# A change to a kernel

A Trainium2 kernel in Tile for eight cores. Each change is traced through the code before it is run; then its result is given, and at the end why.

## The inputs

From the reference program:

~~~python
kernel_name = 'mk_conv_attn_hybrid_d2_conv_nchw512_r4_dbc99f'
~~~

The reference program's inputs, by name, type and shape, before any split over the cores:

~~~text
x: bfloat16 [16, 128, 28, 28]
L0_conv_dw_w: bfloat16 [128, 1, 3, 3]
L0_conv_dw_b: bfloat16 [128]
L0_conv_bn1_g: bfloat16 [128]
L0_conv_bn1_b: bfloat16 [128]
L0_conv_bn1_m: bfloat16 [128]
L0_conv_bn1_v: bfloat16 [128]
L0_conv_pw_w: bfloat16 [128, 128, 1, 1]
L0_conv_pw_b: bfloat16 [128]
L0_conv_bn2_g: bfloat16 [128]
L0_conv_bn2_b: bfloat16 [128]
L0_conv_bn2_m: bfloat16 [128]
L0_conv_bn2_v: bfloat16 [128]
L1_attn_Wq: bfloat16 [128, 128]
L1_attn_Wk: bfloat16 [128, 128]
L1_attn_Wv: bfloat16 [128, 128]
L1_ffn_Wr: bfloat16 [128, 8]
L1_ffn_W1: bfloat16 [8, 128, 512]
L1_ffn_b1: bfloat16 [8, 512]
L1_ffn_W2: bfloat16 [8, 512, 128]
L1_ffn_b2: bfloat16 [8, 128]
~~~

## The kernel

This version passes the check below.

~~~python
from concourse import mybir
DT = mybir.dt
BF = DT.bfloat16
F32 = DT.float32
F16 = DT.float16
ALU = mybir.AluOpType
ACTF = mybir.ActivationFunctionType
AX = mybir.AxisListType
NB = 2
S = 784
H = 392
C = 98
NC = 4
E = 8
O2 = 512 - H
def input_shard_spec():
    return {"x": (("core_a", "core_b", "hbm"), None, None, None)}
def kernel(tc, ins, outs):
    nc = tc.nc
    out = outs[0]
    with (
        tc.sbuf_pool(name="const", bufs=1) as cp,
        tc.sbuf_pool(name="work", bufs=2) as wp,
        tc.sbuf_pool(name="hid", bufs=4) as hp,
        tc.psum_pool(name="ph", bufs=2) as pph,
        tc.psum_pool(name="pf", bufs=3) as ppf,
        tc.psum_pool(name="py", bufs=1) as ppy,
    ):
        nc.scalar.preload_act_table(ACTF.Gelu)
        xs = [cp.tile([128, S], BF, name=f"xb{b}") for b in range(NB)]
        dww = cp.tile([128, 9], BF, name="dww")
        vec = cp.tile([128, 10], BF, name="vec")
        names = ["dw_b", "bn1_g", "bn1_b", "bn1_m", "bn1_v", "pw_b", "bn2_g", "bn2_b", "bn2_m", "bn2_v"]
        pww = cp.tile([128, 128], BF, name="pww")
        wqkv = cp.tile([128, 3, 128], BF, name="wqkv")
        wr = cp.tile([128, E], BF, name="wr")
        w1 = cp.tile([128, E, 512], BF, name="w1")
        w2 = cp.tile([128, E, 512], BF, name="w2")
        b1p = cp.tile([128, 512], BF, name="b1p")
        b2p = cp.tile([128, 128], BF, name="b2p")
        def ldvec(eng, i):
            eng.dma_start(out=vec[:, i : i + 1], in_=ins["L0_conv_" + names[i]][:].unsqueeze(1))
        nc.sync.dma_start(out=xs[0][:], in_=ins["x"][0].rearrange("c h w -> c (h w)"))
        nc.scalar.dma_start(out=dww[:], in_=ins["L0_conv_dw_w"][:].rearrange("c o h w -> c (o h w)"))
        nc.sync.dma_start(out=xs[1][:], in_=ins["x"][1].rearrange("c h w -> c (h w)"))
        for i in (4, 1, 0):
            ldvec(nc.sync, i)
        for i in (3, 2):
            ldvec(nc.scalar, i)
        nc.scalar.dma_start(out=pww[:], in_=ins["L0_conv_pw_w"][:].rearrange("o c h w -> o (c h w)"))
        def eye(name, dt, diag, rest):
            t = cp.tile([128, 128], dt, name=name)
            nc.gpsimd.memset(t[:], rest)
            nc.gpsimd.affine_select(
                out=t[:], in_=t[:], pattern=[[-1, 128]], compare_op=ALU.not_equal, fill=diag, base=0, channel_multiplier=1
            )
            return t
        ident = eye("ident", BF, 1.0, 0.0)
        gm = cp.tile([128, 32, 4], F32, name="gm")
        nc.gpsimd.memset(gm[:], 0.25)
        nc.gpsimd.affine_select(
            out=gm[:], in_=gm[:], pattern=[[-4, 32], [0, 4]], compare_op=ALU.is_ge, fill=0.0, base=0, channel_multiplier=1
        )
        nc.gpsimd.affine_select(
            out=gm[:], in_=gm[:], pattern=[[4, 32], [0, 4]], compare_op=ALU.is_ge, fill=0.0, base=3, channel_multiplier=-1
        )
        mhalf = cp.tile([128, 8], F32, name="mhalf")
        nc.gpsimd.memset(mhalf[:], -0.5)
        phalf = cp.tile([128, 8], F32, name="phalf")
        nc.gpsimd.memset(phalf[:], 0.5)
        for i in (8, 9, 6, 5, 7):
            ldvec(nc.gpsimd, i)
        nc.gpsimd.memset(b1p[:], 0.0)
        nc.gpsimd.memset(b2p[:], 0.0)
        cen = eye("cen", BF, 127.0 / 128.0, -1.0 / 128.0)
        cen16 = eye("cen16", F16, 127.0 / 128.0, -1.0 / 128.0)
        jn = cp.tile([128, 1], BF, name="jn")
        nc.gpsimd.memset(jn[:], 1.0 / 128.0)
        sel = cp.tile([128, E, 128], BF, name="sel")
        nc.gpsimd.memset(sel[:], 0.0)
        nc.gpsimd.affine_select(
            out=sel[:], in_=sel[:], pattern=[[-1, E], [0, 128]], compare_op=ALU.not_equal, fill=1.0 / 128.0, base=0,
            channel_multiplier=1,
        )
        msk = cp.tile([C, 3, 4, C], BF, name="msk")
        nc.gpsimd.memset(msk[:], 1.0)
        for k, q in ((0, 0), (1, 0), (1, 3), (2, 0)):
            nc.gpsimd.affine_select(
                out=msk[:, k, q, :], in_=msk[:, k, q, :], pattern=[[1, C]], compare_op=ALU.is_ge, fill=0.0, base=0,
                channel_multiplier=-1,
            )
        gpads = []
        for u in range(4):
            gp_ = cp.tile([C, NC, 128], BF, name=f"gpad{u}")
            nc.gpsimd.memset(gp_[:], 0.0)
            gpads.append(gp_)
        for i, n in enumerate(["Wq", "Wk", "Wv"]):
            nc.sync.dma_start(out=wqkv[:, i, :], in_=ins["L1_attn_" + n][:, :])
        nc.sync.dma_start(out=b1p[:E, :], in_=ins["L1_ffn_b1"][:, :])
        for q in range(4):
            nc.sync.dma_start(out=w1[:, 2 * q : 2 * q + 2, :], in_=ins["L1_ffn_W1"][2 * q : 2 * q + 2].rearrange("e d h -> d e h"))
        nc.sync.dma_start(out=wr[:], in_=ins["L1_ffn_Wr"][:, :])
        nc.sync.dma_start(out=b2p[:E, :], in_=ins["L1_ffn_b2"][:, :])
        for q in range(4):
            nc.sync.dma_start(
                out=w2[:, 2 * q : 2 * q + 2, :],
                in_=ins["L1_ffn_W2"][2 * q : 2 * q + 2].rearrange("e (p c) d -> p e (c d)", c=4),
            )
        def power(o, i, ex):
            nc.gpsimd.tensor_tensor(o, i, ex[: i.shape[0], : i.shape[1]], op=ALU.pow)
        def halves(ps):
            return [ps[:, O2:512], ps[:, 512 : 512 + H]]
        def hs_(t, h):
            return t[:, h * H : (h + 1) * H]
        dwf = cp.tile([128, 9], F32, name="dwf")
        nc.vector.tensor_copy(dwf[:], dww[:])
        dg = cp.tile([128, 9, 128], BF, name="dg")
        taps = [4, 0, 1, 2, 3, 5, 6, 7, 8]
        for t in taps:
            nc.vector.tensor_scalar(dg[:, t, :], ident[:], dwf[:, t : t + 1], None, op0=ALU.mult)
        nws = cp.tile([128, 1], F32, name="nws")
        nc.vector.tensor_reduce(nws[:], dwf[:], axis=AX.X, op=ALU.add, negate=True)
        vf = cp.tile([128, 10], F32, name="vf")
        sc = cp.tile([128, 2], F32, name="sc")
        bi = cp.tile([128, 2], F32, name="bi")
        def fold_bn(k):
            o = 5 * k
            nc.vector.tensor_copy(vf[:, o : o + 5], vec[:, o : o + 5])
            ve = cp.tile([128, 1], F32, name=f"ve{k}")
            nc.vector.tensor_scalar(ve[:], vf[:, o + 4 : o + 5], 1e-5, None, op0=ALU.add)
            rs = cp.tile([128, 1], F32, name=f"rs{k}")
            power(rs[:], ve[:], mhalf)
            dlt = cp.tile([128, 1], F32, name=f"dl{k}")
            nc.vector.tensor_sub(dlt[:], vf[:, o : o + 1], vf[:, o + 3 : o + 4])
            nc.vector.tensor_mul(sc[:, k : k + 1], rs[:], vf[:, o + 1 : o + 2])
            nc.vector.scalar_tensor_tensor(
                out=bi[:, k : k + 1], in0=dlt[:], scalar=sc[:, k : k + 1], in1=vf[:, o + 2 : o + 3], op0=ALU.mult, op1=ALU.add
            )
        pwt = cp.tile([128, 128], BF, name="pwt")
        wqk = cp.tile([128, 2, 128], BF, name="wqk")
        wv = cp.tile([128, 128], BF, name="wv")
        wrc = cp.tile([128, E], F16, name="wrc")
        w1f = cp.tile([128, E, 512], F16, name="w1f")
        def prep_pw():
            ps = ppf.tile([128, 512], F32, name="f")
            tp = ps[:].bitcast(BF)
            nc.tensor.transpose(tp[:, 0:128], pww[:], ident[:])
            nc.vector.tensor_copy(pwt[:], tp[:, 0:128])
        def prep_qkv():
            ps = ppf.tile([128, 512], F32, name="f")
            tp = ps[:].bitcast(BF)
            for i in range(3):
                nc.tensor.transpose(tp[:, 128 * i : 128 * (i + 1)], wqkv[:, i, :], ident[:])
            nc.vector.tensor_scalar(wqk[:], tp[:, 0:256].rearrange("p (a b) -> p a b", a=2), 4.0, None, op0=ALU.mult)
            nc.vector.tensor_copy(wv[:], tp[:, 256:384])
        def prep_w1(q):
            ps = pph.tile([128, 1024], F32, name="h")
            for k in range(2):
                o = ps[:, 512 * k : 512 * (k + 1)]
                nc.tensor.matmul(o, lhsT=cen[:], rhs=w1[:, 2 * q + k, :], start=True, stop=False)
                nc.tensor.matmul(o, lhsT=sel[:, 2 * q + k, :], rhs=b1p[:], start=False, stop=True)
            o_ = w1f[:, 2 * q : 2 * q + 2, :].rearrange("p a b -> p (a b)")
            if q % 2 == 0:
                nc.scalar.activation(o_, ps[:], ACTF.Identity)
            else:
                nc.vector.tensor_copy(o_, ps[:])
        def prep_wr():
            ps = ppf.tile([128, 512], F32, name="f")
            nc.tensor.matmul(ps[:, 0:E], lhsT=cen[:], rhs=wr[:], start=True, stop=True)
            nc.vector.tensor_copy(wrc[:], ps[:, 0:E])
        xps = [cp.tile([128, S], F16, name=f"xp{b}") for b in range(NB)]
        def stage_a(b):
            xb = xs[b]
            x3 = xb[:].rearrange("p (h w) -> p h w", h=28)
            st = wp.tile([128, 2, 6], F32, name="st")
            for h in range(2):
                nc.vector.bn_stats(st[:, h, :], hs_(xb, h))
            mv = wp.tile([128, 2], F32, name="mv")
            nc.vector.bn_aggr(mv[:], st[:].rearrange("p a b -> p (a b)"))
            nc.vector.scalar_tensor_tensor(
                out=mv[:, 1:2], in0=mv[:, 0:1], scalar=mv[:, 0:1], in1=mv[:, 1:2], op0=ALU.mult, op1=ALU.add
            )
            psc = pph.tile([128, 1024], F32, name="h")
            o3 = [o.rearrange("p (a b) -> p a b", a=14) for o in halves(psc)]
            for hf in range(2):
                for t in taps:
                    dy, dx = divmod(t, 3)
                    r0, r1 = max(14 * hf, 1 - dy), min(14 * hf + 14, 29 - dy)
                    c0, c1 = max(0, 1 - dx), min(28, 29 - dx)
                    nc.tensor.matmul(
                        o3[hf][:, r0 - 14 * hf : r1 - 14 * hf, c0:c1],
                        lhsT=dg[:, t, :],
                        rhs=x3[:, r0 + dy - 1 : r1 + dy - 1, c0 + dx - 1 : c1 + dx - 1],
                        start=(t == 4),
                        stop=False,
                        skip_group_check=True,
                    )
            yield
            psg = ppf.tile([128, 512], F32, name="f")
            nc.tensor.matmul(psg[:, 0:2], lhsT=gm[:].rearrange("p a b -> p (a b)"), rhs=mv[:], start=True, stop=True)
            gs = wp.tile([128, 4], F32, name="gs")
            nc.vector.tensor_copy(gs[:, 0:2], psg[:, 0:2])
            mb = wp.tile([128, 1], BF, name="mb")
            nc.vector.tensor_copy(mb[:], psg[:, 0:1])
            nc.vector.scalar_tensor_tensor(
                out=gs[:, 2:3], in0=gs[:, 0:1], scalar=gs[:, 0:1], in1=gs[:, 1:2], op0=ALU.mult, op1=ALU.subtract
            )
            nc.vector.tensor_scalar(gs[:, 3:4], gs[:, 2:3], -1.0, 1e-5, op0=ALU.mult, op1=ALU.add)
            rstd = wp.tile([128, 1], F32, name="rstd")
            power(rstd[:], gs[:, 3:4], mhalf)
            if b == 0:
                fold_bn(0)
            for hf in range(2):
                todo = []
                r = 0 if hf == 0 else 13
                for dx in range(3):
                    todo.append(((0 if hf == 0 else 6) + dx, o3[hf][:, r, :], 28))
                for side in range(2):
                    cc = 0 if side == 0 else 27
                    for dy in range(3):
                        a, z = 0, 14
                        if hf == 0 and dy == 0:
                            a = 1
                        if hf == 1 and dy == 2:
                            z = 13
                        todo.append((3 * dy + 2 * side, o3[hf][:, a:z, cc], z - a))
                for k, (t, o, n) in enumerate(todo):
                    nc.tensor.matmul(
                        o, lhsT=dg[:, t, :], rhs=mb[:, 0:1].to_broadcast([128, n]), start=False, stop=(k == len(todo) - 1),
                        skip_group_check=True,
                    )
            sb = wp.tile([128, 3], F32, name="sb")
            nc.vector.tensor_mul(sb[:, 0:1], rstd[:], sc[:, 0:1])
            nc.vector.tensor_mul(sb[:, 1:2], gs[:, 0:1], nws[:])
            nc.vector.scalar_tensor_tensor(
                out=sb[:, 2:3], in0=sb[:, 1:2], scalar=sb[:, 0:1], in1=bi[:, 0:1], op0=ALU.mult, op1=ALU.add
            )
            yield
            h1 = wp.tile([128, S], BF, name="h1")
            am = wp.tile([128, 8], F32, name="am")
            for hf, o in enumerate(halves(psc)):
                nc.scalar.activation(hs_(h1, hf), o, ACTF.Relu, bias=sb[:, 2:3], scale=sb[:, 0:1])
                nc.vector.tensor_reduce(am[:, hf : hf + 1], hs_(h1, hf), axis=AX.X, op=ALU.max)
            nc.vector.tensor_scalar(am[:, 2:3], am[:, 0:1], am[:, 1:2], 4.0, op0=ALU.max, op1=ALU.is_ge)
            if b == 0:
                prep_pw()
            pwm = wp.tile([128, 128], BF, name="pwm")
            nc.vector.tensor_scalar(pwm[:], pwt[:], am[:, 2:3], None, op0=ALU.mult)
            yield
            if b == 0:
                fold_bn(1)
            psp = pph.tile([128, 1024], F32, name="h")
            h2 = wp.tile([128, S], F32, name="h2")
            for hf, o in enumerate(halves(psp)):
                nc.tensor.matmul(o, lhsT=pwm[:], rhs=hs_(h1, hf), start=True, stop=True)
                nc.scalar.activation(hs_(h2, hf), o, ACTF.Relu, bias=bi[:, 1:2], scale=sc[:, 1:2])
                nc.vector.tensor_reduce(am[:, 4 + hf : 5 + hf], hs_(h2, hf), axis=AX.X, op=ALU.max)
            nc.vector.tensor_scalar(am[:, 6:7], am[:, 4:5], am[:, 5:6], 0.001, op0=ALU.max, op1=ALU.is_ge)
            yield
            for hf in range(2):
                nc.vector.scalar_tensor_tensor(
                    out=hs_(xps[b], hf), in0=hs_(h2, hf), scalar=am[:, 6:7], in1=hs_(xb, hf), op0=ALU.mult, op1=ALU.add
                )
            yield
        sks = [cp.tile([128, S], BF, name=f"sk{b}") for b in range(NB)]
        svs = [cp.tile([C, 2 * NC, 128], BF, name=f"sv{b}") for b in range(NB)]
        units = {}
        def bcast_rows(ps, col):
            for j in range(NC):
                nc.tensor.matmul(
                    ps[:, j * C : (j + 1) * C], lhsT=col[:, j : j + 1].to_broadcast([C, 128]), rhs=ident[:C, :C],
                    start=True, stop=True,
                )
        def stage_b(b, h):
            u = 2 * b + h
            xp = hs_(xps[b], h)
            sk, sv = sks[b], svs[b]
            f = lambda: ppf.tile([128, 512], F32, name="f")
            ps1 = f()
            nc.tensor.matmul(ps1[:, :H], lhsT=cen16[:], rhs=xp, start=True, stop=True)
            sq = wp.tile([128, H], BF, name="sq")
            nc.scalar.activation(sq[:], ps1[:, :H], ACTF.Square)
            xc = wp.tile([128, H], F16, name="xc")
            nc.vector.tensor_copy(xc[:], ps1[:, :H])
            yield
            ps2 = f()
            for j in range(NC):
                nc.tensor.matmul(ps2[:C, j : j + 1], lhsT=sq[:, j * C : (j + 1) * C], rhs=jn[:], start=True, stop=True)
            sd = wp.tile([C, 3, NC], F32, name="sd")
            nc.vector.tensor_scalar(sd[:, 0, :], ps2[:C, 0:NC], 1e-5, None, op0=ALU.add)
            power(sd[:, 1, :], sd[:, 0, :], phalf)
            stb = wp.tile([C, NC], BF, name="stb")
            nc.vector.tensor_copy(stb[:], sd[:, 1, :])
            nc.vector.tensor_scalar(sd[:, 2, :], sd[:, 1, :], 0.3, None, op0=ALU.mult)
            yield
            ps3 = f()
            bcast_rows(ps3, stb)
            std = wp.tile([128, H], F32, name="std")
            nc.scalar.activation(std[:], ps3[:, :H], ACTF.Identity)
            yield
            sqk = wp.tile([128, H], BF, name="sqk")
            for i, o_ in ((1, hs_(sk, h)), (0, sqk[:])):
                ps = f()
                nc.tensor.matmul(ps[:, :H], lhsT=wqk[:, i, :], rhs=xc[:], start=True, stop=True)
                nc.vector.tensor_tensor(o_, ps[:, :H], std[:], op=ALU.is_ge)
                yield
            psv = f()
            for j in range(NC):
                nc.tensor.matmul(psv[:C, j * 128 : (j + 1) * 128], lhsT=xc[:, j * C : (j + 1) * C], rhs=wv[:], start=True, stop=True)
            nc.vector.tensor_tensor(
                sv[:, NC * h : NC * h + NC, :],
                psv[:C, 0 : NC * 128].rearrange("p (a b) -> p a b", a=NC),
                sd[:, 2, :].unsqueeze(2).to_broadcast([C, NC, 128]),
                op=ALU.is_ge,
            )
            yield
            work = []
            if h == 1:
                mf = wp.tile([C, NC, H], BF, name="mf")
                for j in range(NC):
                    ps = f()
                    nc.tensor.matmul(ps[:C, :H], lhsT=sk[:, j * C : (j + 1) * C], rhs=sqk[:], start=True, stop=True)
                    nc.scalar.activation(mf[:, j, :], ps[:C, :H], ACTF.Sign)
                    work.append((j, 0, NC, mf[:, j, :]))
                    if j % 2:
                        yield
            mt = wp.tile([C, 3, 4, C], BF, name="mt")
            for k, parts in enumerate((((0, 0, 4),), ((1, 0, 3), (3, 3, 1)), ((2, 0, 2),))):
                ps = f()
                n = 0
                for j, p, cnt in parts:
                    nc.tensor.matmul(
                        ps[:C, p * C : (p + cnt) * C],
                        lhsT=sk[:, h * H + j * C : h * H + (j + 1) * C],
                        rhs=sqk[:, j * C : (j + cnt) * C],
                        start=True,
                        stop=True,
                    )
                    work.append((NC * h + j, j, cnt, mt[:, k, p : p + cnt, :].rearrange("p a b -> p (a b)")))
                    n = p + cnt
                nc.vector.scalar_tensor_tensor(
                    out=mt[:, k, :n, :].rearrange("p a b -> p (a b)"),
                    in0=ps[:C, : n * C],
                    scalar=0.1,
                    in1=msk[:, k, :n, :].rearrange("p a b -> p (a b)"),
                    op0=ALU.is_gt,
                    op1=ALU.mult,
                )
            yield
            psa = f()
            for k, (j, i, n, m) in enumerate(work):
                nc.tensor.matmul(
                    psa[:, i * C : (i + n) * C], lhsT=sv[:, j, :], rhs=m, start=(k == 0), stop=(k == len(work) - 1),
                    skip_group_check=True,
                )
            t16 = wp.tile([128, H], F16, name="t16", bufs=3)
            nc.vector.tensor_tensor(t16[:], psa[:, :H], xp, op=ALU.add)
            yield
            ps4 = f()
            nc.tensor.matmul(ps4[:, :H], lhsT=cen16[:], rhs=t16[:], start=True, stop=True)
            sq2 = wp.tile([128, H], BF, name="sq2")
            nc.scalar.activation(sq2[:], ps4[:, :H], ACTF.Square)
            tcs = wp.tile([128, H], F16, name="tcs")
            nc.vector.tensor_copy(tcs[:], ps4[:, :H])
            yield
            ps5 = f()
            for j in range(NC):
                nc.tensor.matmul(ps5[:C, j : j + 1], lhsT=sq2[:, j * C : (j + 1) * C], rhs=jn[:], start=True, stop=True)
            va2 = wp.tile([C, NC], F32, name="va2")
            nc.vector.tensor_scalar(va2[:], ps5[:C, 0:NC], 1e-5, None, op0=ALU.add)
            rs2 = wp.tile([C, NC], BF, name="rs2")
            power(rs2[:], va2[:], mhalf)
            yield
            ps6 = f()
            bcast_rows(ps6, rs2)
            xh = wp.tile([128, H], F16, name="xh")
            nc.vector.tensor_tensor(xh[:], ps6[:, :H], tcs[:], op=ALU.mult)
            xh1 = wp.tile([128, H], F16, name="xh1")
            nc.gpsimd.tensor_scalar(xh1[:], xh[:], 1.0, 1.0, op0=ALU.mult, op1=ALU.add)
            yield
            psl = f()
            for j in range(NC):
                nc.tensor.matmul(psl[:C, j * E : (j + 1) * E], lhsT=xh[:, j * C : (j + 1) * C], rhs=wrc[:], start=True, stop=True)
            L = psl[:C, 0 : NC * E].rearrange("p (a b) -> p a b", a=NC)
            def bc(ap):
                return ap.unsqueeze(2).to_broadcast([C, NC, E])
            m12 = wp.tile([C, 2, NC], F32, name="m12")
            nc.vector.tensor_reduce(m12[:, 0, :], L, axis=AX.X, op=ALU.max)
            e1 = wp.tile([C, NC, E], F32, name="e1")
            nc.vector.tensor_tensor(e1[:], L, bc(m12[:, 0, :]), op=ALU.is_ge)
            l2 = wp.tile([C, NC, E], F32, name="l2")
            nc.vector.scalar_tensor_tensor(out=l2[:], in0=e1[:], scalar=-1e30, in1=L, op0=ALU.mult, op1=ALU.add)
            nc.vector.tensor_reduce(m12[:, 1, :], l2[:], axis=AX.X, op=ALU.max)
            yield
            e2 = wp.tile([C, NC, E], F32, name="e2")
            nc.vector.tensor_tensor(e2[:], l2[:], bc(m12[:, 1, :]), op=ALU.is_ge)
            dd = wp.tile([C, 4, NC], F32, name="dd")
            nc.vector.tensor_sub(dd[:, 0, :], m12[:, 0, :], m12[:, 1, :])
            nc.scalar.activation(dd[:, 1, :], dd[:, 0, :], ACTF.Tanh, scale=0.5)
            nc.vector.tensor_scalar(dd[:, 2, :], dd[:, 1, :], 0.5, 0.5, op0=ALU.mult, op1=ALU.add)
            nc.vector.tensor_scalar(dd[:, 3, :], dd[:, 1, :], -0.5, 0.5, op0=ALU.mult, op1=ALU.add)
            nc.vector.tensor_tensor(e1[:], e1[:], bc(dd[:, 2, :]), op=ALU.mult)
            nc.vector.tensor_tensor(e2[:], e2[:], bc(dd[:, 3, :]), op=ALU.mult)
            g = gpads[u]
            nc.vector.tensor_tensor(g[:, :, :E], e1[:], e2[:], op=ALU.add)
            yield
            pgt = f()
            gtp = pgt[:].bitcast(BF)
            for j in range(NC):
                nc.tensor.transpose(gtp[:, j * C : (j + 1) * C], g[:, j, :], ident[:C, :C])
            gt = wp.tile([128, H], BF, name="gt")
            nc.vector.tensor_copy(gt[:], gtp[:, 0:H])
            scr = nc.dram_tensor(f"gscr{u}", [E, H], BF)
            nc.sync.dma_start(out=scr[:, :], in_=gt[:E, :])
            gb = wp.tile([128, E, H], BF, name="gb")
            nc.sync.dma_start(out=gb[:], in_=scr[:, :].partition_broadcast(128))
            units[u] = (xh1, gt, gb, t16)
            yield
        def stage_c(b, h):
            xh1, gt, gb, t16 = units[2 * b + h]
            py = ppy.tile([128, 512], F32, name="y")
            y = py[:, :H]
            pend = []
            def second(e, cpair, hs):
                hg = hp.tile([128, 2, H], BF, name="hg")
                nc.vector.tensor_tensor(hg[:], hs[:], gb[:, e, :].unsqueeze(1).to_broadcast([128, 2, H]), op=ALU.mult)
                for k in range(2):
                    c = 2 * cpair + k
                    nc.tensor.matmul(
                        y, lhsT=w2[:, e, c * 128 : (c + 1) * 128], rhs=hg[:, k, :], start=(e == 0 and c == 0), stop=False
                    )
            for e in range(E):
                for cpair in range(2):
                    ph = pph.tile([128, 1024], F32, name="h")
                    for k, o in enumerate(halves(ph)):
                        wl = w1f[:, e, :].rearrange("p (h c) -> p c h", c=4)[:, 2 * cpair + k, :]
                        nc.tensor.matmul(o, lhsT=wl, rhs=xh1[:], start=True, stop=True)
                    hs = hp.tile([128, 2, H], BF, name="hs")
                    nc.scalar.activation(hs[:].rearrange("p a b -> p (a b)"), ph[:, O2 : O2 + S], ACTF.Gelu)
                    pend.append((e, cpair, hs))
                    if len(pend) > 2:
                        second(*pend.pop(0))
                    yield
            for p in pend:
                second(*p)
            nc.tensor.matmul(y, lhsT=b2p[:], rhs=gt[:], start=False, stop=True)
            ob = wp.tile([128, H], BF, name="ob")
            nc.vector.tensor_tensor(ob[:], y, t16[:], op=ALU.add)
            every = wp.tile([128, 8, H], BF, name="every")
            with tc.collective(replica_groups=[list(range(8))], shared_outs=[every[:]], sems=1) as cc:
                (recv,) = cc.sems
                cc.remote_dma_broadcast_einops(every[:], ob[:], remote_sem=recv, repeat="R p f -> S p R f")
                cc.wait_inc(recv, 16, acquire=[every[:]])
            nc.sync.dma_start(
                out=out[:].rearrange("(r n) c h w -> n c r (h w)", n=NB)[b][:, :, h * H : (h + 1) * H], in_=every[:]
            )
            yield
        def preps():
            prep_qkv()
            yield
            for q in range(4):
                prep_w1(q)
                yield
            prep_wr()
            yield
        def run(*gens):
            gens = list(gens)
            while gens:
                for g in list(gens):
                    try:
                        next(g)
                    except StopIteration:
                        gens.remove(g)
        def chain(*gens):
            for g in gens:
                yield from g
        def many(g, n):
            while True:
                for _ in range(n):
                    try:
                        next(g)
                    except StopIteration:
                        return
                yield
        run(stage_a(0), stage_a(1), preps())
        run(stage_b(0, 0))
        cs = (lambda: (yield from chain(*(stage_c(b, h) for b in range(NB) for h in range(2)))))()
        bs = chain(stage_b(0, 1), stage_b(1, 0), stage_b(1, 1))
        run(many(bs, 2), cs)
~~~

## The check

Each version is built for the chip and then run in the instruction-level simulator with its race detector on. The run must end, and the outputs must be finite and agree with the reference within bounds. A version can fail by a data race, a semaphore race, a deadlock, NaN or inf, wrong values, a read of memory that it has not written, or a refusal by the build. The simulator fills memory that was never written with NaN and refuses most reads of bytes that still belong to an earlier tile. Tile gives a tile its slot at its first write; tiles of one tag take their slots in the order in which the code first writes them, while other ready work may be reordered; a deadlock over slots is found when the kernel is built.

## Change 1, to the kernel above

~~~diff
--- before.py
+++ after.py
@@ -21,12 +21,11 @@
     with (
         tc.sbuf_pool(name="const", bufs=1) as cp,
         tc.sbuf_pool(name="work", bufs=2) as wp,
-        tc.sbuf_pool(name="hid", bufs=4) as hp,
-        tc.psum_pool(name="ph", bufs=2) as pph,
+        tc.sbuf_pool(name="hid", bufs=8) as hp,
+        tc.psum_pool(name="ph", bufs=4) as pph,
         tc.psum_pool(name="pf", bufs=3) as ppf,
         tc.psum_pool(name="py", bufs=1) as ppy,
     ):
-        nc.scalar.preload_act_table(ACTF.Gelu)
         xs = [cp.tile([128, S], BF, name=f"xb{b}") for b in range(NB)]
         dww = cp.tile([128, 9], BF, name="dww")
         vec = cp.tile([128, 10], BF, name="vec")
@@ -42,82 +41,86 @@
             eng.dma_start(out=vec[:, i : i + 1], in_=ins["L0_conv_" + names[i]][:].unsqueeze(1))
         nc.sync.dma_start(out=xs[0][:], in_=ins["x"][0].rearrange("c h w -> c (h w)"))
         nc.scalar.dma_start(out=dww[:], in_=ins["L0_conv_dw_w"][:].rearrange("c o h w -> c (o h w)"))
-        nc.sync.dma_start(out=xs[1][:], in_=ins["x"][1].rearrange("c h w -> c (h w)"))
+        nc.scalar.preload_act_table(ACTF.Gelu)
         for i in (4, 1, 0):
             ldvec(nc.sync, i)
         for i in (3, 2):
             ldvec(nc.scalar, i)
-        nc.scalar.dma_start(out=pww[:], in_=ins["L0_conv_pw_w"][:].rearrange("o c h w -> o (c h w)"))
-        def eye(name, dt, diag, rest):
-            t = cp.tile([128, 128], dt, name=name)
-            nc.gpsimd.memset(t[:], rest)
-            nc.gpsimd.affine_select(
-                out=t[:], in_=t[:], pattern=[[-1, 128]], compare_op=ALU.not_equal, fill=diag, base=0, channel_multiplier=1
-            )
-            return t
-        ident = eye("ident", BF, 1.0, 0.0)
+        ident = cp.tile([128, 128], BF, name="ident")
+        nc.gpsimd.memset(ident[:], 0.0)
+        nc.gpsimd.affine_select(
+            out=ident[:], in_=ident[:], pattern=[[-1, 128]], compare_op=ALU.not_equal, fill=1.0, base=0, channel_multiplier=1
+        )
+        warm = cp.tile([128, 512], BF, name="warm")
+        nc.vector.memset(warm[:], 0.0)
+        psw = ppy.tile([128, 512], F32, name="y")
+        for k in range(7):
+            nc.tensor.matmul(psw[:], lhsT=warm[:, 0:128], rhs=warm[:], start=True, stop=True)
+        mhalf = cp.tile([128, 8], F32, name="mhalf")
+        nc.vector.memset(mhalf[:], -0.5)
+        phalf = cp.tile([128, 8], F32, name="phalf")
+        nc.vector.memset(phalf[:], 0.5)
         gm = cp.tile([128, 32, 4], F32, name="gm")
-        nc.gpsimd.memset(gm[:], 0.25)
+        nc.vector.memset(gm[:], 0.25)
         nc.gpsimd.affine_select(
             out=gm[:], in_=gm[:], pattern=[[-4, 32], [0, 4]], compare_op=ALU.is_ge, fill=0.0, base=0, channel_multiplier=1
         )
         nc.gpsimd.affine_select(
             out=gm[:], in_=gm[:], pattern=[[4, 32], [0, 4]], compare_op=ALU.is_ge, fill=0.0, base=3, channel_multiplier=-1
         )
-        mhalf = cp.tile([128, 8], F32, name="mhalf")
-        nc.gpsimd.memset(mhalf[:], -0.5)
-        phalf = cp.tile([128, 8], F32, name="phalf")
-        nc.gpsimd.memset(phalf[:], 0.5)
-        for i in (8, 9, 6, 5, 7):
-            ldvec(nc.gpsimd, i)
-        nc.gpsimd.memset(b1p[:], 0.0)
-        nc.gpsimd.memset(b2p[:], 0.0)
-        cen = eye("cen", BF, 127.0 / 128.0, -1.0 / 128.0)
-        cen16 = eye("cen16", F16, 127.0 / 128.0, -1.0 / 128.0)
+        nc.scalar.dma_start(out=pww[:], in_=ins["L0_conv_pw_w"][:].rearrange("o c h w -> o (c h w)"))
+        nc.sync.dma_start(out=xs[1][:], in_=ins["x"][1].rearrange("c h w -> c (h w)"))
+        for i in (9, 6, 5):
+            ldvec(nc.sync, i)
+        for i in (8, 7):
+            ldvec(nc.scalar, i)
+        for i, n in enumerate(["Wq", "Wk", "Wv"]):
+            nc.scalar.dma_start(out=wqkv[:, i, :], in_=ins["L1_attn_" + n][:, :])
+        cen = cp.tile([128, 128], BF, name="cen")
+        cen16 = cp.tile([128, 128], F16, name="cen16")
         jn = cp.tile([128, 1], BF, name="jn")
-        nc.gpsimd.memset(jn[:], 1.0 / 128.0)
-        sel = cp.tile([128, E, 128], BF, name="sel")
-        nc.gpsimd.memset(sel[:], 0.0)
-        nc.gpsimd.affine_select(
-            out=sel[:], in_=sel[:], pattern=[[-1, E], [0, 128]], compare_op=ALU.not_equal, fill=1.0 / 128.0, base=0,
-            channel_multiplier=1,
-        )
         msk = cp.tile([C, 3, 4, C], BF, name="msk")
-        nc.gpsimd.memset(msk[:], 1.0)
-        for k, q in ((0, 0), (1, 0), (1, 3), (2, 0)):
-            nc.gpsimd.affine_select(
-                out=msk[:, k, q, :], in_=msk[:, k, q, :], pattern=[[1, C]], compare_op=ALU.is_ge, fill=0.0, base=0,
-                channel_multiplier=-1,
-            )
-        gpads = []
-        for u in range(4):
-            gp_ = cp.tile([C, NC, 128], BF, name=f"gpad{u}")
-            nc.gpsimd.memset(gp_[:], 0.0)
-            gpads.append(gp_)
-        for i, n in enumerate(["Wq", "Wk", "Wv"]):
-            nc.sync.dma_start(out=wqkv[:, i, :], in_=ins["L1_attn_" + n][:, :])
-        nc.sync.dma_start(out=b1p[:E, :], in_=ins["L1_ffn_b1"][:, :])
-        for q in range(4):
-            nc.sync.dma_start(out=w1[:, 2 * q : 2 * q + 2, :], in_=ins["L1_ffn_W1"][2 * q : 2 * q + 2].rearrange("e d h -> d e h"))
-        nc.sync.dma_start(out=wr[:], in_=ins["L1_ffn_Wr"][:, :])
-        nc.sync.dma_start(out=b2p[:E, :], in_=ins["L1_ffn_b2"][:, :])
-        for q in range(4):
-            nc.sync.dma_start(
-                out=w2[:, 2 * q : 2 * q + 2, :],
-                in_=ins["L1_ffn_W2"][2 * q : 2 * q + 2].rearrange("e (p c) d -> p e (c d)", c=4),
-            )
+        gpads = [cp.tile([C, NC, 128], BF, name=f"gpad{u}") for u in range(4)]
+        def consts():
+            nc.vector.tensor_scalar(cen16[:], ident[:], -1.0 / 128.0, None, op0=ALU.add)
+            nc.vector.tensor_scalar(cen[:], ident[:], -1.0 / 128.0, None, op0=ALU.add)
+            nc.vector.memset(jn[:], 1.0 / 128.0)
+            nc.vector.memset(msk[:], 1.0)
+            for k, q in ((0, 0), (1, 0), (1, 3), (2, 0)):
+                nc.gpsimd.affine_select(
+                    out=msk[:, k, q, :], in_=msk[:, k, q, :], pattern=[[1, C]], compare_op=ALU.is_ge, fill=0.0, base=0,
+                    channel_multiplier=-1,
+                )
+            nc.vector.memset(b1p[:], 0.0)
+            nc.vector.memset(b2p[:], 0.0)
+            for g in gpads:
+                nc.vector.memset(g[:], 0.0)
+        def loads():
+            nc.sync.dma_start(out=b1p[:E, :], in_=ins["L1_ffn_b1"][:, :])
+            for q in range(4):
+                nc.sync.dma_start(
+                    out=w1[:, 2 * q : 2 * q + 2, :], in_=ins["L1_ffn_W1"][2 * q : 2 * q + 2].rearrange("e d h -> d e h")
+                )
+            nc.sync.dma_start(out=wr[:], in_=ins["L1_ffn_Wr"][:, :])
+            nc.sync.dma_start(out=b2p[:E, :], in_=ins["L1_ffn_b2"][:, :])
+            for q in range(4):
+                nc.sync.dma_start(
+                    out=w2[:, 2 * q : 2 * q + 2, :],
+                    in_=ins["L1_ffn_W2"][2 * q : 2 * q + 2].rearrange("e (p c) d -> p e (c d)", c=4),
+                )
         def power(o, i, ex):
             nc.gpsimd.tensor_tensor(o, i, ex[: i.shape[0], : i.shape[1]], op=ALU.pow)
-        def halves(ps):
-            return [ps[:, O2:512], ps[:, 512 : 512 + H]]
         def hs_(t, h):
             return t[:, h * H : (h + 1) * H]
         dwf = cp.tile([128, 9], F32, name="dwf")
         nc.vector.tensor_copy(dwf[:], dww[:])
         dg = cp.tile([128, 9, 128], BF, name="dg")
         taps = [4, 0, 1, 2, 3, 5, 6, 7, 8]
-        for t in taps:
-            nc.vector.tensor_scalar(dg[:, t, :], ident[:], dwf[:, t : t + 1], None, op0=ALU.mult)
+        for k, t in enumerate(taps):
+            if k % 3 == 2:
+                nc.scalar.activation(dg[:, t, :], ident[:], ACTF.Identity, scale=dwf[:, t : t + 1])
+            else:
+                nc.vector.tensor_scalar(dg[:, t, :], ident[:], dwf[:, t : t + 1], None, op0=ALU.mult)
         nws = cp.tile([128, 1], F32, name="nws")
         nc.vector.tensor_reduce(nws[:], dwf[:], axis=AX.X, op=ALU.add, negate=True)
         vf = cp.tile([128, 10], F32, name="vf")
@@ -153,17 +156,16 @@
                 nc.tensor.transpose(tp[:, 128 * i : 128 * (i + 1)], wqkv[:, i, :], ident[:])
             nc.vector.tensor_scalar(wqk[:], tp[:, 0:256].rearrange("p (a b) -> p a b", a=2), 4.0, None, op0=ALU.mult)
             nc.vector.tensor_copy(wv[:], tp[:, 256:384])
-        def prep_w1(q):
-            ps = pph.tile([128, 1024], F32, name="h")
-            for k in range(2):
-                o = ps[:, 512 * k : 512 * (k + 1)]
-                nc.tensor.matmul(o, lhsT=cen[:], rhs=w1[:, 2 * q + k, :], start=True, stop=False)
-                nc.tensor.matmul(o, lhsT=sel[:, 2 * q + k, :], rhs=b1p[:], start=False, stop=True)
-            o_ = w1f[:, 2 * q : 2 * q + 2, :].rearrange("p a b -> p (a b)")
-            if q % 2 == 0:
-                nc.scalar.activation(o_, ps[:], ACTF.Identity)
+        def prep_w1(e):
+            if e == 0:
+                nc.vector.tensor_scalar(b1p[:E, :], b1p[:E, :], 1.0 / 128.0, None, op0=ALU.mult)
+            ps = pph.tile([128, 512], F32, name="h")
+            nc.tensor.matmul(ps[:], lhsT=cen[:], rhs=w1[:, e, :], start=True, stop=False)
+            nc.tensor.matmul(ps[:], lhsT=ident[:, e : e + 1].to_broadcast([128, 128]), rhs=b1p[:], start=False, stop=True)
+            if e % 4 == 3:
+                nc.vector.tensor_copy(w1f[:, e, :], ps[:])
             else:
-                nc.vector.tensor_copy(o_, ps[:])
+                nc.scalar.activation(w1f[:, e, :], ps[:], ACTF.Identity)
         def prep_wr():
             ps = ppf.tile([128, 512], F32, name="f")
             nc.tensor.matmul(ps[:, 0:E], lhsT=cen[:], rhs=wr[:], start=True, stop=True)
@@ -180,8 +182,8 @@
             nc.vector.scalar_tensor_tensor(
                 out=mv[:, 1:2], in0=mv[:, 0:1], scalar=mv[:, 0:1], in1=mv[:, 1:2], op0=ALU.mult, op1=ALU.add
             )
-            psc = pph.tile([128, 1024], F32, name="h")
-            o3 = [o.rearrange("p (a b) -> p a b", a=14) for o in halves(psc)]
+            psc = [pph.tile([128, 512], F32, name="h")[:, :H] for _ in range(2)]
+            o3 = [o.rearrange("p (a b) -> p a b", a=14) for o in psc]
             for hf in range(2):
                 for t in taps:
                     dy, dx = divmod(t, 3)
@@ -238,7 +240,7 @@
             yield
             h1 = wp.tile([128, S], BF, name="h1")
             am = wp.tile([128, 8], F32, name="am")
-            for hf, o in enumerate(halves(psc)):
+            for hf, o in enumerate(psc):
                 nc.scalar.activation(hs_(h1, hf), o, ACTF.Relu, bias=sb[:, 2:3], scale=sb[:, 0:1])
                 nc.vector.tensor_reduce(am[:, hf : hf + 1], hs_(h1, hf), axis=AX.X, op=ALU.max)
             nc.vector.tensor_scalar(am[:, 2:3], am[:, 0:1], am[:, 1:2], 4.0, op0=ALU.max, op1=ALU.is_ge)
@@ -249,9 +251,9 @@
             yield
             if b == 0:
                 fold_bn(1)
-            psp = pph.tile([128, 1024], F32, name="h")
+            psp = [pph.tile([128, 512], F32, name="h")[:, :H] for _ in range(2)]
             h2 = wp.tile([128, S], F32, name="h2")
-            for hf, o in enumerate(halves(psp)):
+            for hf, o in enumerate(psp):
                 nc.tensor.matmul(o, lhsT=pwm[:], rhs=hs_(h1, hf), start=True, stop=True)
                 nc.scalar.activation(hs_(h2, hf), o, ACTF.Relu, bias=bi[:, 1:2], scale=sc[:, 1:2])
                 nc.vector.tensor_reduce(am[:, 4 + hf : 5 + hf], hs_(h2, hf), axis=AX.X, op=ALU.max)
@@ -281,7 +283,7 @@
             sq = wp.tile([128, H], BF, name="sq")
             nc.scalar.activation(sq[:], ps1[:, :H], ACTF.Square)
             xc = wp.tile([128, H], F16, name="xc")
-            nc.vector.tensor_copy(xc[:], ps1[:, :H])
+            nc.scalar.activation(xc[:], ps1[:, :H], ACTF.Identity)
             yield
             ps2 = f()
             for j in range(NC):
@@ -353,7 +355,7 @@
                     psa[:, i * C : (i + n) * C], lhsT=sv[:, j, :], rhs=m, start=(k == 0), stop=(k == len(work) - 1),
                     skip_group_check=True,
                 )
-            t16 = wp.tile([128, H], F16, name="t16", bufs=3)
+            t16 = wp.tile([128, H], F16, name="t16", bufs=4)
             nc.vector.tensor_tensor(t16[:], psa[:, :H], xp, op=ALU.add)
             yield
             ps4 = f()
@@ -361,7 +363,7 @@
             sq2 = wp.tile([128, H], BF, name="sq2")
             nc.scalar.activation(sq2[:], ps4[:, :H], ACTF.Square)
             tcs = wp.tile([128, H], F16, name="tcs")
-            nc.vector.tensor_copy(tcs[:], ps4[:, :H])
+            nc.scalar.activation(tcs[:], ps4[:, :H], ACTF.Identity)
             yield
             ps5 = f()
             for j in range(NC):
@@ -375,7 +377,7 @@
             bcast_rows(ps6, rs2)
             xh = wp.tile([128, H], F16, name="xh")
             nc.vector.tensor_tensor(xh[:], ps6[:, :H], tcs[:], op=ALU.mult)
-            xh1 = wp.tile([128, H], F16, name="xh1")
+            xh1 = wp.tile([128, H], F16, name="xh1", bufs=4)
             nc.gpsimd.tensor_scalar(xh1[:], xh[:], 1.0, 1.0, op0=ALU.mult, op1=ALU.add)
             yield
             psl = f()
@@ -408,22 +410,27 @@
             gtp = pgt[:].bitcast(BF)
             for j in range(NC):
                 nc.tensor.transpose(gtp[:, j * C : (j + 1) * C], g[:, j, :], ident[:C, :C])
-            gt = wp.tile([128, H], BF, name="gt")
+            gt = wp.tile([128, H], BF, name="gt", bufs=4)
             nc.vector.tensor_copy(gt[:], gtp[:, 0:H])
             scr = nc.dram_tensor(f"gscr{u}", [E, H], BF)
             nc.sync.dma_start(out=scr[:, :], in_=gt[:E, :])
-            gb = wp.tile([128, E, H], BF, name="gb")
+            gb = wp.tile([128, E, H], BF, name="gb", bufs=4)
             nc.sync.dma_start(out=gb[:], in_=scr[:, :].partition_broadcast(128))
             units[u] = (xh1, gt, gb, t16)
             yield
-        def stage_c(b, h):
-            xh1, gt, gb, t16 = units[2 * b + h]
+        def stage_c(b, h, lo=0, hi=H):
+            n = hi - lo
+            u = 2 * b + h
+            xh1, gt, gb, t16 = units[u]
             py = ppy.tile([128, 512], F32, name="y")
-            y = py[:, :H]
+            y = py[:, :n]
             pend = []
+            cnt = [0]
             def second(e, cpair, hs):
-                hg = hp.tile([128, 2, H], BF, name="hg")
-                nc.vector.tensor_tensor(hg[:], hs[:], gb[:, e, :].unsqueeze(1).to_broadcast([128, 2, H]), op=ALU.mult)
+                hg = hp.tile([128, 2, n], BF, name=f"hg{n}", bufs=4)
+                eng = nc.gpsimd if cnt[0] % 4 == 3 else nc.vector
+                cnt[0] += 1
+                eng.tensor_tensor(hg[:], hs[:], gb[:, e, lo:hi].unsqueeze(1).to_broadcast([128, 2, n]), op=ALU.mult)
                 for k in range(2):
                     c = 2 * cpair + k
                     nc.tensor.matmul(
@@ -431,59 +438,52 @@
                     )
             for e in range(E):
                 for cpair in range(2):
-                    ph = pph.tile([128, 1024], F32, name="h")
-                    for k, o in enumerate(halves(ph)):
+                    hs = hp.tile([128, 2, n], BF, name=f"hs{n}", bufs=8 if n == H else 4)
+                    if n == H:
+                        ph = [pph.tile([128, 512], F32, name="h")[:, :n] for k in range(2)]
+                    else:
+                        pt = pph.tile([128, 512], F32, name="h")
+                        ph = [pt[:, k * n : (k + 1) * n] for k in range(2)]
+                    for k, o in enumerate(ph):
                         wl = w1f[:, e, :].rearrange("p (h c) -> p c h", c=4)[:, 2 * cpair + k, :]
-                        nc.tensor.matmul(o, lhsT=wl, rhs=xh1[:], start=True, stop=True)
-                    hs = hp.tile([128, 2, H], BF, name="hs")
-                    nc.scalar.activation(hs[:].rearrange("p a b -> p (a b)"), ph[:, O2 : O2 + S], ACTF.Gelu)
+                        nc.tensor.matmul(o, lhsT=wl, rhs=xh1[:, lo:hi], start=True, stop=True)
+                        if n == H:
+                            nc.scalar.activation(hs[:, k, :], o, ACTF.Gelu)
+                    if n != H:
+                        nc.scalar.activation(hs[:].rearrange("p a b -> p (a b)"), pt[:, : 2 * n], ACTF.Gelu)
                     pend.append((e, cpair, hs))
-                    if len(pend) > 2:
+                    if len(pend) > (6 if u == 0 else 2):
                         second(*pend.pop(0))
-                    yield
             for p in pend:
                 second(*p)
-            nc.tensor.matmul(y, lhsT=b2p[:], rhs=gt[:], start=False, stop=True)
-            ob = wp.tile([128, H], BF, name="ob")
-            nc.vector.tensor_tensor(ob[:], y, t16[:], op=ALU.add)
-            every = wp.tile([128, 8, H], BF, name="every")
+            nc.tensor.matmul(y, lhsT=b2p[:], rhs=gt[:, lo:hi], start=False, stop=True)
+            ob = wp.tile([128, n], BF, name=f"ob{n}")
+            nc.vector.tensor_tensor(ob[:], y, t16[:, lo:hi], op=ALU.add)
+            every = wp.tile([128, 8, n], BF, name=f"every{n}")
             with tc.collective(replica_groups=[list(range(8))], shared_outs=[every[:]], sems=1) as cc:
                 (recv,) = cc.sems
                 cc.remote_dma_broadcast_einops(every[:], ob[:], remote_sem=recv, repeat="R p f -> S p R f")
                 cc.wait_inc(recv, 16, acquire=[every[:]])
             nc.sync.dma_start(
-                out=out[:].rearrange("(r n) c h w -> n c r (h w)", n=NB)[b][:, :, h * H : (h + 1) * H], in_=every[:]
-            )
-            yield
-        def preps():
-            prep_qkv()
-            yield
-            for q in range(4):
-                prep_w1(q)
-                yield
-            prep_wr()
-            yield
-        def run(*gens):
-            gens = list(gens)
-            while gens:
-                for g in list(gens):
-                    try:
-                        next(g)
-                    except StopIteration:
-                        gens.remove(g)
-        def chain(*gens):
-            for g in gens:
-                yield from g
-        def many(g, n):
-            while True:
-                for _ in range(n):
-                    try:
-                        next(g)
-                    except StopIteration:
-                        return
-                yield
-        run(stage_a(0), stage_a(1), preps())
+                out=out[:].rearrange("(r n) c h w -> n c r (h w)", n=NB)[b][:, :, h * H + lo : h * H + hi], in_=every[:]
+            )
+        def run(g):
+            for _ in g:
+                pass
+        run(stage_a(0))
+        consts()
+        prep_qkv()
+        loads()
+        prep_wr()
         run(stage_b(0, 0))
-        cs = (lambda: (yield from chain(*(stage_c(b, h) for b in range(NB) for h in range(2)))))()
-        bs = chain(stage_b(0, 1), stage_b(1, 0), stage_b(1, 1))
-        run(many(bs, 2), cs)
+        for e in range(E):
+            prep_w1(e)
+        run(stage_a(1))
+        run(stage_b(0, 1))
+        run(stage_b(1, 0))
+        run(stage_b(1, 1))
+        stage_c(0, 0)
+        stage_c(0, 1)
+        stage_c(1, 0)
+        stage_c(1, 1, 0, H // 2)
+        stage_c(1, 1, H // 2, H)
~~~

### Trace

1. The hunks in diff order.
 - Pools: `hid` goes from 4 to 8, `ph` from 2 to 4; the Gelu table preload moves after two DMAs.
 - Setup: `eye` and `sel` go; `ident` is inline; `warm`/`psw` (pool `py`, tag `y`) are new; memsets move to VectorE; vector loads move to sync and scalar; `consts()` and `loads()` are delayed functions; `halves` goes.
 - `dg`: every third tap on ScalarE.
 - `prep_w1`: one expert per call, one bank, bias through `ident[:, e:e+1]`.
 - `stage_a`: `psc` and `psp` become pairs of one-bank tiles.
 - `stage_b`: `xc`, `tcs` on ScalarE; `t16`, `xh1`, `gt`, `gb` at bufs=4.
 - `stage_c`: plain function with `lo`, `hi`; tags carry `n`; a quarter of `hg` on GpSimd; deeper `pend`.
 - Driver: strictly sequential, five `stage_c` calls.

2. PSUM banks. All `h` tiles are now `[128, 512]` F32, 2048 bytes, one bank: 4 banks. `f` has 3 and `y` has 1, so 8 of 8. A leftover 1024-wide `h` tile would break this; `prep_w1`, `psc`, `psp`, `ph` and `pt` are all 512 wide. The total fits exactly.

3. SBUF bytes per partition.
 - `const`: `w1`, `w2`, `w1f` 24576; `xs`, `xps`, `sks` 9408; `svs` 4096; `gpads` 4096; `msk` 2368; `dg` 2304; the rest about 6.3 KB; about 53120.
 - `work` at two buffers: about 28350 each (`every392` 6272, `every196` 3136, `h2` 3136, `mf` 3136 and so on), about 56700.
 - Four buffers: 3 × 800 + 6272 = 8672, times 4 = 34688.
 - `hid`: `hs392` 12544, `hg392` 6272, `hs196` 3200, `hg196` 3200, together 25216.
 The sum is about 169.7 KB, some 166 KiB, against the roughly 208 KiB usable that the Trainium skill gives under "SBUF — State Buffer". There is room.

4. The warm-up. `nc.vector.memset(warm[:], 0.0)` precedes seven matmuls of 128 × 512 into `psw`, each with start and stop. Nothing reads `psw`. Does it hold the only `y` slot for ever? Its last accessor is the seventh matmul, so its release follows that, and `py` of `stage_c(0, 0)` can be placed. The later group begins with `start=(e == 0 and c == 0)`, which overwrites whatever the warm-up left. Closed.

5. Vector loads. `fold_bn(0)` reads columns 0 to 4: `(4, 1, 0)` on sync and `(3, 2)` on scalar. `fold_bn(1)` reads 5 to 9: `(9, 6, 5)` and `(8, 7)`. All ten are loaded before the fold in code.

6. Delayed constants. Is anything read before `consts()`? `stage_a(0)` runs first and touches `xs`, `dg`, `gm`, `nws`, `mhalf`, `ident`, `pww`, `vec`: all written above it. Outside `consts()`, `cen`, `cen16`, `jn`, `msk` and `gpads` are first read in `prep_wr`, `stage_b` or `prep_w1`, all after `consts()`. `phalf` is set at the top. `wr` is read by `prep_wr`, which follows `loads()`. `b1p` is memset in `consts()` and its first 8 rows are loaded afterwards; `b2p` likewise. No read comes first.

7. Constant values. `cen = ident - 1/128` gives 127/128 on the diagonal and -1/128 elsewhere; both are exact in bf16 and fp16. They equal the old `eye` fills.

8. `prep_w1` by hand. For e=0, `b1p[:E, :]` is scaled by 1/128, once, a power of two, exact barring subnormals. The bias operand `ident[:, e : e + 1].to_broadcast([128, 128])` has element [k, m] = 1 when k = e, so the product is `b1p[e, n]` in every output row, which is b1/128. The old `sel` put the 1/128 in the stationary side: same number. Rows 8 to 127 of `b1p` are zero. A step-0 stationary operand has one partition dimension and one free step, legal for dim-0 partition addressing; `bcast_rows` has the same shape of operand. For e=7, `e % 4 == 3` sends evacuation to VectorE. The `start=True, stop=False` then `False, True` pair is alone in its bank. Correct for all eight.

9. `dg` on ScalarE: taps with k = 2, 5, 8 take `scale=dwf[:, t : t + 1]`, an fp32 `[128, 1]` pointer, which ACTIVATE accepts per "ScalarE: Activation LUTs" of the Trainium skill. It computes `ident * dwf`, as the VectorE form does.

10. `stage_a` pairs. `psc[0]`, `psc[1]` are views `[:, :392]`; 14 × 28 = 392 fits the rearrange. Tap 4 with `start` covers the full half; taps then add, and the border matmuls add into the same tile. First writes are hf=0 then hf=1, matching creation order. `psp` takes the remaining two `h` slots. `stage_a(1)` gets slots after `prep_w1` tiles are evacuated. No cycle.

11. `units` lifetime. All four `stage_b` calls now precede every `stage_c`, so four copies of `xh1`, `gt`, `gb`, `t16` may be live at once. Each has `bufs=4`. Would two-buffer tiles be held across? `xh`, `tcs`, `g` and the rest are last read inside their own `stage_b`; `gpads` are per unit. A fifth allocation of the four never happens, since the split call reuses `units[3]`. Closed.

12. `stage_c(0, 0)` slots. `pend` may reach 7 before a pop. Trips 0 to 5 pop nothing; trip 6 makes seven live `hs` and calls `second` on pair 0; trip 7 uses slot 7; trip 8 needs slot 0, whose reader is the `hg` multiply of trip 6, already earlier in code. Eight slots suffice. The last trip, 15, leaves 6 pending, drained by the loop after. `hg` slot 0 is needed again by the fifth `second`, after the first's two matmuls, which wait only on `y`. `ph` uses two of four `h` slots per trip, freed by the two activations. Later units pop above 2, shallower. For n=196, 3 live `hs196` against 4. No deadlock.

13. `hg` on GpSimd: `hs`, `gb` and `hg` are all SBUF, so its inability to touch PSUM is not met. `cnt` 3, 7, 11, 15 go there. The consumer is a matmul, a cross-engine dependency that Tile orders; `hs` comes from ScalarE. No consecutive Pool-to-Pool data across cores occurs.

14. The half-width unit. `pt[:, 0:196]` and `pt[:, 196:392]` share one bank, both with `start=True`. Does the second start destroy the first half? "PSUM — Partial Sum Buffer" in the Trainium skill says only bits are cleared, not data, and nothing accumulates here afterwards. The activation reads `pt[:, : 2 * n]` = 392 columns, all written, into `hs196` of 2 × 196. `w1f` is rearranged as before; `xh1[:, lo:hi]`, `gb[:, e, lo:hi]`, `gt[:, lo:hi]` and `t16[:, lo:hi]` agree at 196. Output columns are 392 to 588 and 588 to 784: all 784 covered.

15. Collectives. There are five: three on `every392` with two slots, two on `every196`. The third reuses slot 0, as a third use did with one tag before. Local reuse follows the output DMA; the readiness of peers is inside `tc.collective`, whose lines are not shown. The wait of 16 does not depend on `f` in the printed lines. Each 196 row is 392 bytes, element aligned; the Trainium skill states no stricter rule for this helper. The program is symmetric across cores, and each collective sends before its `wait_inc`, so no core's send waits on a later one.

16. Names and generators. `sel`, `eye`, `halves`, `preps`, `many`, `chain` have no remaining users. Both yields of `stage_c` are gone, so a plain call runs it; `stage_a` and `stage_b` keep theirs and go through `run`.

17. Weighing. No fault was found. The riskiest new access is the reading of four `units` after all `stage_b` calls, closed by `bufs=4` on `xh1`, `gt`, `gb`, `t16`; next is the 196-wide broadcast, whose helper is unseen. The forecast is a pass.

Verdict before the run: it passes the check (chance of passing: 86 in 100).

### Result

The version passed the check.

## Why change 1 passed

A near version read memory that it had not written, or went out of bounds:

~~~text
concourse.bass_interp.WorkerFailure: Worker process crashed during simulation: 1 (exit code 1), 2 (exit code 1), 3 (exit code 1), 4 (exit code 1), 5 (exit code 1), 6 (exit code 1), 7 (exit code 1), 8 (exit code 1)
Worker 1 raised RuntimeError: Attempt to read data for sbuf tensor wrc_192 (id: 39) accessed memory that's uninitialized
(The other workers' errors are in this exception's `raised`, and on stderr.)
~~~

From that version to this one:

~~~diff
--- before.py
+++ after.py
@@ -474,7 +474,7 @@
         consts()
         prep_qkv()
-        run(stage_b(0, 0))
         loads()
         prep_wr()
+        run(stage_b(0, 0))
         for e in range(E):
             prep_w1(e)
~~~

The order broke in the near version at the router weights. `stage_b` reads them in `nc.tensor.matmul(psl[:C, j * E : (j + 1) * E], lhsT=xh[:, j * C : (j + 1) * C], rhs=wrc[:], start=True, stop=True)`. The only writer of `wrc` is `nc.vector.tensor_copy(wrc[:], ps[:, 0:E])` in `prep_wr`.

In this version the driver calls `loads()`, then `prep_wr()`, then `run(stage_b(0, 0))`. So `wr` is loaded, `wrc` is written from it, and the read follows.

The near version called `run(stage_b(0, 0))` before both. Its message names the tensor, `wrc_192`, as uninitialized; the `psl` matmul is the only printed read of `wrc`. The deciding rule fits the code and the message: Tile takes dependencies from accesses in the order in which the code makes them, so a read traced before any write has no producer to wait for, and the later write can only be ordered behind it.

The kernel before the change was protected by `preps()`, which ran `prep_wr()` in the first `run(...)`, before any `stage_b`. `w1f` is safe as well: it is read only in `stage_c`, after all eight `prep_w1(e)`.

The trace in hindsight. The pass was reached, but step 6 closed the ordering only in part. It says `wr` "is read by `prep_wr`, which follows `loads()`" and never follows `wrc` from `prep_wr` to the `psl` matmul in `stage_b`, the link that broke in the near version.

Step 12 is false where it says of the two matmuls of the first `second` "which wait only on `y`": they also read `hg` and `w2`, so they wait for the multiply and the weight load. The slot count there still holds. Step 1 is too broad where it says "memsets move to VectorE": `nc.gpsimd.memset(ident[:], 0.0)` stays on GpSimd, which changes nothing in the verdict.

Step 15 rests on lines of `tc.collective` that are not printed. The doubt that step 17 leaves about the 196-wide broadcast is settled for the simulator; no run on a chip is shown.

To carry over. When setup work moves out of an interleaved prologue into a sequential driver, follow each prepared tile, not only the raw load behind it, from its writer to its first read in code order.
